# Mamba-2 mixer recast channel-major: decay by prefix sum and a DRAM broadcast, quadrant-packed dt, output and gating accumulated in transposed form

A Trainium2 kernel in Tile, reviewed for correctness before it was run.

## The reference

~~~python
import numpy as np
import jax
import jax.numpy as jnp
def _softmax(x, axis=-1):
    return jax.nn.softmax(x, axis=axis)
def _gelu(x):
    return jax.nn.gelu(x, approximate=True)
def _silu(x):
    return jax.nn.silu(x)
def _sigmoid(x):
    return jax.nn.sigmoid(x)
def _layernorm(x, axis=-1, eps=1e-05):
    m = jnp.mean(x, axis=axis, keepdims=True)
    v = jnp.var(x, axis=axis, keepdims=True)
    return (x - m) / jnp.sqrt(v + eps)
def _scatter_add(tgt, idx, src, axis=0):
    return tgt.at[idx].add(src)
def _segment_sum(src, seg, n):
    return jax.ops.segment_sum(src, seg, n)
kernel_name = 'mk_adaln_d1_jaxref_r4_6833bc'
def setup_inputs(seed: int=0):
    np.random.seed(seed)
    _w = jnp.asarray
    def _L0_attn_setup():
        import jax, jax.numpy as jnp
        import numpy as np
        D_MODEL = 256
        D_STATE = 128
        D_CONV = 4
        HEADDIM = 64
        EXPAND = 2
        NGROUPS = 1
        CHUNK = 64
        D_INNER = EXPAND * D_MODEL
        NHEADS = D_INNER // HEADDIM
        CONV_DIM = D_INNER + 2 * NGROUPS * D_STATE
        D_IN_PROJ = 2 * D_INNER + 2 * NGROUPS * D_STATE + NHEADS
        EPS = 1e-05
        def _causal_dwconv(x, w, b):
            xp = jnp.pad(x, ((0, 0), (D_CONV - 1, 0), (0, 0))).transpose(0, 2, 1)
            y = jax.lax.conv_general_dilated(xp, w[:, None, :], window_strides=(1,), padding='VALID', dimension_numbers=('NCH', 'OIH', 'NCH'), feature_group_count=w.shape[0])
            return y.transpose(0, 2, 1) + b
        def _ssd(x, dt, A, Bm, Cm):
            b, l, h, p = x.shape
            g, n = (Bm.shape[2], Bm.shape[3])
            nc = l // CHUNK
            xc = x.reshape(b, nc, CHUNK, h, p)
            dtc = dt.reshape(b, nc, CHUNK, h)
            Bc = jnp.repeat(Bm.reshape(b, nc, CHUNK, g, n), h // g, axis=3)
            Cc = jnp.repeat(Cm.reshape(b, nc, CHUNK, g, n), h // g, axis=3)
            dA = dtc * A
            dA_cs = jnp.cumsum(dA, axis=2)
            xt = xc * dtc[..., None]
            diff = dA_cs[:, :, :, None, :] - dA_cs[:, :, None, :, :]
            causal = jnp.tril(jnp.ones((CHUNK, CHUNK), bool))[None, None, :, :, None]
            Lmat = jnp.where(causal, jnp.exp(diff), 0.0)
            scores = jnp.einsum('bcihn,bcjhn->bcijh', Cc, Bc) * Lmat
            y_diag = jnp.einsum('bcijh,bcjhp->bcihp', scores, xt)
            decay_states = jnp.exp(dA_cs[:, :, -1:, :] - dA_cs)
            states = jnp.einsum('bcjhn,bcjh,bcjhp->bchpn', Bc, decay_states, xt)
            chunk_decay = jnp.exp(dA_cs[:, :, -1, :])
            def step(s_prev, inp):
                cd, st = inp
                return (cd[:, :, None, None] * s_prev + st, s_prev)
            init = jnp.zeros((b, h, p, n), x.dtype)
            _, prev_states = jax.lax.scan(step, init, (jnp.moveaxis(chunk_decay, 1, 0), jnp.moveaxis(states, 1, 0)))
            prev_states = jnp.moveaxis(prev_states, 0, 1)
            y_off = jnp.einsum('bcihn,bcih,bchpn->bcihp', Cc, jnp.exp(dA_cs), prev_states)
            return (y_diag + y_off).reshape(b, l, h, p)
        key = jax.random.key(seed)
        ks = jax.random.split(key, 9)
        B, L = (1, 1024)
        hidden_states = jax.random.normal(ks[0], (B, L, D_MODEL), jnp.float32)
        W_in = jax.random.normal(ks[1], (D_MODEL, D_IN_PROJ), jnp.float32) * D_MODEL ** (-0.5)
        conv_w = jax.random.normal(ks[2], (CONV_DIM, D_CONV), jnp.float32) * D_CONV ** (-0.5)
        conv_b = jnp.zeros((CONV_DIM,), jnp.float32)
        dt = jnp.exp(jax.random.uniform(ks[3], (NHEADS,), jnp.float32) * (np.log(0.1) - np.log(0.001)) + np.log(0.001))
        dt_bias = dt + jnp.log(-jnp.expm1(-dt))
        A_log = jnp.log(jax.random.uniform(ks[4], (NHEADS,), jnp.float32) * 15.0 + 1.0)
        D = jax.random.normal(ks[5], (NHEADS,), jnp.float32)
        norm_w = jnp.ones((D_INNER,), jnp.float32)
        W_out = jax.random.normal(ks[6], (D_INNER, D_MODEL), jnp.float32) * D_INNER ** (-0.5)
        return {'hidden_states': hidden_states, 'W_in': W_in, 'conv_w': conv_w, 'conv_b': conv_b, 'dt_bias': dt_bias, 'A_log': A_log, 'D': D, 'norm_w': norm_w, 'W_out': W_out}
    _L0_attn_in = _L0_attn_setup()
    def _L0_ffn_setup():
        import jax, jax.numpy as jnp
        import numpy as np
        THRESHOLD = 0.1
        key = jax.random.key(seed)
        k1, k2, k3 = jax.random.split(key, 3)
        B, S, D, E = (4, 1024, 256, 8)
        inputs = jax.random.normal(k1, (B, S, D), dtype=jnp.float32)
        gate_w = jax.random.normal(k2, (D, E), dtype=jnp.float32) * 0.02
        gate_b = jnp.zeros((E,), dtype=jnp.float32)
        expert_w = jax.random.normal(k3, (E, D, D), dtype=jnp.float32) * 0.02
        expert_b = jnp.zeros((E, D), dtype=jnp.float32)
        return {'inputs': inputs, 'gate_w': gate_w, 'gate_b': gate_b, 'expert_w': expert_w, 'expert_b': expert_b}
    _L0_ffn_in = _L0_ffn_setup()
    _L0_c = _w((lambda *s: np.random.randn(*s).astype(np.float32) * 0.05)(8, 256))
    _L0_wmod = _w((lambda *s: np.random.randn(*s).astype(np.float32) * 0.05)(256, 6 * 256) * 256 ** (-0.5))
    _d = {'L0_attn_hidden_states': _L0_attn_in['hidden_states'], 'L0_attn_W_in': _L0_attn_in['W_in'], 'L0_attn_conv_w': _L0_attn_in['conv_w'], 'L0_attn_conv_b': _L0_attn_in['conv_b'], 'L0_attn_dt_bias': _L0_attn_in['dt_bias'], 'L0_attn_A_log': _L0_attn_in['A_log'], 'L0_attn_D': _L0_attn_in['D'], 'L0_attn_norm_w': _L0_attn_in['norm_w'], 'L0_attn_W_out': _L0_attn_in['W_out'], 'L0_ffn_gate_w': _L0_ffn_in['gate_w'], 'L0_ffn_gate_b': _L0_ffn_in['gate_b'], 'L0_ffn_expert_w': _L0_ffn_in['expert_w'], 'L0_ffn_expert_b': _L0_ffn_in['expert_b'], 'L0_c': _L0_c, 'L0_wmod': _L0_wmod}
    _x0 = _d['L0_attn_hidden_states']
    _d['L0_attn_hidden_states'] = jax.random.normal(jax.random.fold_in(jax.random.key(seed), 1), (8, 2048, 256), dtype=_x0.dtype)
    del _x0
    return _d
def reference(L0_attn_hidden_states, L0_attn_W_in, L0_attn_conv_w, L0_attn_conv_b, L0_attn_dt_bias, L0_attn_A_log, L0_attn_D, L0_attn_norm_w, L0_attn_W_out, L0_ffn_gate_w, L0_ffn_gate_b, L0_ffn_expert_w, L0_ffn_expert_b, L0_c, L0_wmod):
    def _L0_attn_ref(hidden_states, W_in, conv_w, conv_b, dt_bias, A_log, D, norm_w, W_out):
        import jax, jax.numpy as jnp
        import numpy as np
        D_MODEL = 256
        D_STATE = 128
        D_CONV = 4
        HEADDIM = 64
        EXPAND = 2
        NGROUPS = 1
        CHUNK = 64
        D_INNER = EXPAND * D_MODEL
        NHEADS = D_INNER // HEADDIM
        CONV_DIM = D_INNER + 2 * NGROUPS * D_STATE
        D_IN_PROJ = 2 * D_INNER + 2 * NGROUPS * D_STATE + NHEADS
        EPS = 1e-05
        def _causal_dwconv(x, w, b):
            xp = jnp.pad(x, ((0, 0), (D_CONV - 1, 0), (0, 0))).transpose(0, 2, 1)
            y = jax.lax.conv_general_dilated(xp, w[:, None, :], window_strides=(1,), padding='VALID', dimension_numbers=('NCH', 'OIH', 'NCH'), feature_group_count=w.shape[0])
            return y.transpose(0, 2, 1) + b
        def _ssd(x, dt, A, Bm, Cm):
            b, l, h, p = x.shape
            g, n = (Bm.shape[2], Bm.shape[3])
            nc = l // CHUNK
            xc = x.reshape(b, nc, CHUNK, h, p)
            dtc = dt.reshape(b, nc, CHUNK, h)
            Bc = jnp.repeat(Bm.reshape(b, nc, CHUNK, g, n), h // g, axis=3)
            Cc = jnp.repeat(Cm.reshape(b, nc, CHUNK, g, n), h // g, axis=3)
            dA = dtc * A
            dA_cs = jnp.cumsum(dA, axis=2)
            xt = xc * dtc[..., None]
            diff = dA_cs[:, :, :, None, :] - dA_cs[:, :, None, :, :]
            causal = jnp.tril(jnp.ones((CHUNK, CHUNK), bool))[None, None, :, :, None]
            Lmat = jnp.where(causal, jnp.exp(diff), 0.0)
            scores = jnp.einsum('bcihn,bcjhn->bcijh', Cc, Bc) * Lmat
            y_diag = jnp.einsum('bcijh,bcjhp->bcihp', scores, xt)
            decay_states = jnp.exp(dA_cs[:, :, -1:, :] - dA_cs)
            states = jnp.einsum('bcjhn,bcjh,bcjhp->bchpn', Bc, decay_states, xt)
            chunk_decay = jnp.exp(dA_cs[:, :, -1, :])
            def step(s_prev, inp):
                cd, st = inp
                return (cd[:, :, None, None] * s_prev + st, s_prev)
            init = jnp.zeros((b, h, p, n), x.dtype)
            _, prev_states = jax.lax.scan(step, init, (jnp.moveaxis(chunk_decay, 1, 0), jnp.moveaxis(states, 1, 0)))
            prev_states = jnp.moveaxis(prev_states, 0, 1)
            y_off = jnp.einsum('bcihn,bcih,bchpn->bcihp', Cc, jnp.exp(dA_cs), prev_states)
            return (y_diag + y_off).reshape(b, l, h, p)
        b, l, _ = hidden_states.shape
        zxbcdt = hidden_states @ W_in
        z = zxbcdt[..., :D_INNER]
        xBC = zxbcdt[..., D_INNER:D_INNER + CONV_DIM]
        dt = zxbcdt[..., D_INNER + CONV_DIM:]
        xBC = jax.nn.silu(_causal_dwconv(xBC, conv_w, conv_b))
        x = xBC[..., :D_INNER].reshape(b, l, NHEADS, HEADDIM)
        Bm = xBC[..., D_INNER:D_INNER + NGROUPS * D_STATE].reshape(b, l, NGROUPS, D_STATE)
        Cm = xBC[..., D_INNER + NGROUPS * D_STATE:].reshape(b, l, NGROUPS, D_STATE)
        dt = jax.nn.softplus(dt + dt_bias)
        A = -jnp.exp(A_log)
        y = _ssd(x, dt, A, Bm, Cm) + x * D[None, None, :, None]
        y = y.reshape(b, l, D_INNER)
        y = y * jax.nn.silu(z)
        y = y * jax.lax.rsqrt(jnp.mean(y * y, axis=-1, keepdims=True) + EPS) * norm_w
        return y @ W_out
    def _L0_ffn_ref(inputs, gate_w, gate_b, expert_w, expert_b):
        import jax, jax.numpy as jnp
        import numpy as np
        THRESHOLD = 0.1
        d = inputs.shape[-1]
        x = inputs.reshape(-1, d)
        gate_logits = jax.nn.softmax(x @ gate_w + gate_b, axis=-1)
        selected = (gate_logits >= THRESHOLD).astype(x.dtype)
        weights = gate_logits * selected
        wsum = jnp.sum(weights, axis=-1, keepdims=True)
        weights = weights / jnp.where(wsum == 0, jnp.ones_like(wsum), wsum)
        E = expert_w.shape[0]
        out = jnp.zeros((x.shape[0], expert_w.shape[-1]), dtype=x.dtype)
        for e in range(E):
            out = out + weights[:, e:e + 1] * (x @ expert_w[e] + expert_b[e])
        return out.reshape(*inputs.shape[:-1], out.shape[-1])
    x = L0_attn_hidden_states
    mod = (_silu(L0_c) @ L0_wmod).reshape(L0_c.shape[0], 6, 1, -1)
    sa, ca, ga, sb, cb, gb = (mod[:, 0], mod[:, 1], mod[:, 2], mod[:, 3], mod[:, 4], mod[:, 5])
    ga = (2 * (ga >= 0) - 1) * jnp.maximum(jnp.abs(ga), 0.25)
    gb = (2 * (gb >= 0) - 1) * jnp.maximum(jnp.abs(gb), 0.25)
    h = _layernorm(x, axis=-1) * (1 + ca) + sa
    x = x + ga * _L0_attn_ref(h, L0_attn_W_in, L0_attn_conv_w, L0_attn_conv_b, L0_attn_dt_bias, L0_attn_A_log, L0_attn_D, L0_attn_norm_w, L0_attn_W_out)
    h = _layernorm(x, axis=-1) * (1 + cb) + sb
    x = x + gb * _L0_ffn_ref(h, L0_ffn_gate_w, L0_ffn_gate_b, L0_ffn_expert_w, L0_ffn_expert_b)
    return x
_drawn_inputs = setup_inputs
def setup_inputs(seed=0):
    import zlib
    import numpy as np
    out = dict(_drawn_inputs(seed))
    spreads = {'L0_attn_conv_b': (0.0, 0.1),
     'L0_attn_norm_w': (1.0, 0.2),
     'L0_ffn_gate_b': (0.0, 0.755),
     'L0_ffn_expert_b': (0.0, 0.735)}
    factors = {'L0_ffn_gate_w': 2.794}
    for name, (base, spread) in spreads.items():
        noise = np.random.default_rng([zlib.crc32(name.encode()), seed]).standard_normal(out[name].shape)
        drawn = base * np.exp(spread * noise) if base else spread * noise
        out[name] = jnp.asarray(drawn.astype(out[name].dtype))
    for name, factor in factors.items():
        out[name] = (out[name] * factor).astype(out[name].dtype)
    return out
~~~

## The kernel before

This version passed the check below.

~~~python
from contextlib import ExitStack
import concourse.bass as bass
import concourse.tile as tile
from concourse import mybir
from concourse.bass import ts
from concourse.masks import make_identity, make_lower_triangular, make_upper_triangular
from concourse._compat import with_exitstack
F32 = mybir.dt.float32
AF = mybir.ActivationFunctionType
ALU = mybir.AluOpType
AX = mybir.AxisListType
P = 128
D_STATE = 128
D_CONV = 4
HEADDIM = 64
THRESHOLD = 0.1
EPS = 1e-5
GATE_MIN = 0.25
@with_exitstack
def kernel_body(
    ctx: ExitStack,
    tc: tile.TileContext,
    x: bass.AP,
    w_in: bass.AP,
    conv_w: bass.AP,
    conv_b: bass.AP,
    dt_bias: bass.AP,
    a_log: bass.AP,
    d_skip: bass.AP,
    norm_w: bass.AP,
    w_out: bass.AP,
    gate_w: bass.AP,
    gate_b: bass.AP,
    expert_w: bass.AP,
    expert_b: bass.AP,
    cond: bass.AP,
    wmod: bass.AP,
    out: bass.AP,
):
    nc = tc.nc
    B, L, DM = x.shape
    NPROJ = w_in.shape[1]
    DI = w_out.shape[0]
    NH = dt_bias.shape[0]
    NE = gate_w.shape[1]
    CD = conv_w.shape[0]
    KD = DM // P
    MI = DI // P
    MC = CD // P
    MB, MCC = MI, MI + 1
    T = 512
    NC = T // P
    NSB = L // T
    HALO = D_CONV - 1
    assert D_STATE == P and L % T == 0 and DI == NH * HEADDIM and DI <= 512 and CD == DI + 2 * P
    n_names = [0]
    def new(pool, shape, tag, bufs=None):
        n_names[0] += 1
        kw = {} if bufs is None else {"bufs": bufs}
        return pool.tile(shape, F32, tag=tag, name=f"{tag}_{n_names[0]}", **kw)
    const = ctx.enter_context(tc.tile_pool(name="const", bufs=1))
    psum = ctx.enter_context(tc.tile_pool(name="psum", bufs=8, space=bass.MemoryType.PSUM))
    def bank():
        return new(psum, [P, 512], "bank")
    ident = new(const, [P, P], "ident")
    make_identity(nc, ident)
    upper = new(const, [P, P], "upper")
    make_upper_triangular(nc, upper, val=1.0, diag=True)
    slower = new(const, [P, P], "slower")
    make_lower_triangular(nc, slower, val=1.0, diag=False)
    ones = new(const, [P, P], "ones")
    nc.gpsimd.memset(ones, 1.0)
    neg_half = new(const, [P, NC], "neg_half")
    nc.gpsimd.memset(neg_half, -0.5)
    io = ctx.enter_context(tc.tile_pool(name="io", bufs=2))
    def load(b, s):
        xt = new(io, [P, NC, DM], "xt", bufs=3)
        nc.sync.dma_start(out=xt, in_=x[b, ts(s, T), :].rearrange("(c p) d -> p c d", p=P))
        return xt
    loaded = {0: load(0, 0)}
    mod_pp = new(const, [P, 4, KD, B], "mod_pp")
    ct = new(const, [P, KD, B], "ct")
    wgate = new(const, [P, KD, 2, DM], "wgate")
    with tc.tile_pool(name="setup", bufs=1) as setup:
        wpp = new(setup, [P, KD, 4, DM], "wpp")
        for n, part in enumerate((0, 1, 3, 4)):
            nc.sync.dma_start(
                out=wpp[:, :, n, :],
                in_=wmod[:, ts(part, DM)].rearrange("(k p) n -> p k n", p=P),
            )
        cond_sb = new(setup, [B, DM], "cond_sb")
        nc.scalar.dma_start(out=cond_sb, in_=cond)
        nc.scalar.activation(cond_sb, cond_sb, AF.Silu)
        for k in range(KD):
            ps = bank()
            nc.tensor.transpose(ps[:, :B], cond_sb[:, ts(k, P)], ident[:B, :B])
            nc.vector.tensor_copy(ct[:, k, :], ps[:, :B])
        for n in range(4):
            for d in range(KD):
                ps = bank()
                for k in range(KD):
                    nc.tensor.matmul(
                        ps[:, :B],
                        wpp[:, k, n, ts(d, P)],
                        ct[:, k, :],
                        start=(k == 0),
                        stop=(k == KD - 1),
                    )
                nc.vector.tensor_scalar(
                    mod_pp[:, n, d, :], ps[:, :B], float(n % 2), None, ALU.add
                )
    w_in_sb = new(const, [P, KD, NPROJ], "w_in_sb")
    nc.sync.dma_start(out=w_in_sb, in_=w_in.rearrange("(k p) n -> p k n", p=P))
    conv_w_sb = new(const, [P, MC, D_CONV], "conv_w_sb")
    conv_b_sb = new(const, [P, MC], "conv_b_sb")
    wo_n = new(const, [P, MI, DM], "wo_n")
    norm_sb = new(const, [P, MI], "norm_sb")
    gate_w_sb = new(const, [P, KD, NE], "gate_w_sb")
    with nc.allow_non_contiguous_dma(reason="small vectors, a channel per partition"):
        nc.scalar.dma_start(out=conv_w_sb, in_=conv_w.rearrange("(m p) k -> p m k", p=P))
        nc.scalar.dma_start(out=conv_b_sb, in_=conv_b.rearrange("(m p) -> p m", p=P))
        nc.scalar.dma_start(out=norm_sb, in_=norm_w.rearrange("(m p) -> p m", p=P))
    nc.scalar.dma_start(out=gate_w_sb, in_=gate_w.rearrange("(k p) e -> p k e", p=P))
    heads = {}
    for name, v in (("dt_bias", dt_bias), ("a_log", a_log), ("d_skip", d_skip), ("gate_b", gate_b)):
        t = new(const, [P, v.shape[0]], name)
        nc.scalar.dma_start(out=t, in_=v.partition_broadcast(P))
        heads[name] = t
    for g, part in enumerate((2, 5)):
        nc.sync.dma_start(
            out=wgate[:, :, g, :],
            in_=wmod[:, ts(part, DM)].rearrange("(k p) n -> p k n", p=P),
        )
    nc.sync.dma_start(out=wo_n, in_=w_out.rearrange("(m p) o -> p m o", p=P))
    we_sb = new(const, [P, KD, NE, DM], "we_sb")
    for e in range(NE):
        nc.sync.dma_start(
            out=we_sb[:, :, e, :], in_=expert_w[e].rearrange("(k p) o -> p k o", p=P)
        )
    eb_sb = new(const, [NE, DM], "eb_sb")
    nc.scalar.dma_start(out=eb_sb, in_=expert_b)
    a_neg = new(const, [P, NH], "a_neg")
    nc.scalar.activation(a_neg, heads["a_log"], AF.Exp)
    nc.vector.tensor_scalar(a_neg, a_neg, -1.0, None, ALU.mult)
    for m in range(MI):
        nc.gpsimd.tensor_scalar(
            wo_n[:, m, :], wo_n[:, m, :], norm_sb[:, m : m + 1], None, ALU.mult
        )
    pb = ctx.enter_context(tc.tile_pool(name="per_batch", bufs=2))
    blk = ctx.enter_context(tc.tile_pool(name="block", bufs=2))
    chk = ctx.enter_context(tc.tile_pool(name="chunk", bufs=2))
    sml = ctx.enter_context(tc.tile_pool(name="small", bufs=2))
    def batch_gates(b):
        rows = new(pb, [P, KD, P], "rows", bufs=1)
        nc.vector.tensor_copy(rows, ct[:, :, b : b + 1].to_broadcast([P, KD, P]))
        ps = bank()
        for k in range(KD):
            nc.tensor.matmul(
                ps, rows[:, k, :], wgate[:, k].rearrange("p g n -> p (g n)"),
                start=(k == 0), stop=(k == KD - 1),
            )
        sign = new(chk, [P, 2 * DM], "conv")
        gates = new(pb, [P, 2, DM], "gates")
        gf = gates.rearrange("p g n -> p (g n)")
        nc.vector.tensor_scalar(sign, ps, 0.0, 2.0, ALU.is_ge, ALU.mult)
        nc.vector.tensor_scalar(gf, ps, -1.0, None, ALU.mult)
        nc.vector.scalar_tensor_tensor(gf, ps, GATE_MIN, gf, ALU.max, ALU.max)
        nc.vector.scalar_tensor_tensor(gf, sign, -1.0, gf, ALU.add, ALU.mult)
        wo = new(pb, [P, MI, DM], "wo")
        nc.gpsimd.tensor_mul(wo, wo_n, gates[:, 0:1, :].to_broadcast([P, MI, DM]))
        return wo, gates[:, 1:2, :]
    def inv_sqrt(res, src, scale):
        n = res.shape[1]
        nc.gpsimd.tensor_scalar(res, src, scale, EPS, ALU.mult, ALU.add)
        nc.gpsimd.tensor_tensor(res, res, neg_half[:, :n], ALU.pow)
    def normed(src):
        stats = new(sml, [P, NC, 6], "stats")
        mv = new(sml, [P, NC, 2], "mv")
        for c in range(NC):
            nc.vector.bn_stats(stats[:, c, :], src[:, c, :])
            nc.vector.bn_aggr(mv[:, c, :], stats[:, c, :])
        rstd = new(sml, [P, NC], "rstd")
        inv_sqrt(rstd, mv[:, :, 1], 1.0)
        xn = new(blk, [P, NC, DM], "xn")
        for c in range(NC):
            nc.vector.tensor_scalar(
                xn[:, c, :], src[:, c, :], mv[:, c, 0:1], rstd[:, c : c + 1],
                ALU.subtract, ALU.mult,
            )
        return xn
    def modulated(xn, b, half):
        ht = new(blk, [P, KD, T], "ht")
        for d in range(KD):
            ps = bank()
            for c in range(NC):
                nc.tensor.transpose(ps[:, ts(c, P)], xn[:, c, ts(d, P)], ident)
            nc.scalar.activation(
                ht[:, d, :], ps, AF.Identity,
                bias=mod_pp[:, 2 * half, d, b : b + 1],
                scale=mod_pp[:, 2 * half + 1, d, b : b + 1],
            )
        return ht
    def project(b, xt, halo, done):
        ht = modulated(normed(xt), b, 0)
        yield
        if halo is None:
            halo = new(blk, [P, MC, HALO], "halo")
            nc.gpsimd.memset(halo, 0.0)
        next_halo = new(blk, [P, MC, HALO], "halo")
        xbc = new(blk, [P, MC, T], "xbc")
        for m in range(MC):
            ps = bank()
            for k in range(KD):
                nc.tensor.matmul(
                    ps, w_in_sb[:, k, DI + m * P : DI + (m + 1) * P], ht[:, k, :],
                    start=(k == 0), stop=(k == KD - 1),
                )
            raw = new(chk, [P, HALO + T], "raw", bufs=3)
            nc.gpsimd.tensor_copy(raw[:, 0:HALO], halo[:, m, :])
            nc.scalar.copy(raw[:, HALO:], ps)
            nc.gpsimd.tensor_copy(next_halo[:, m, :], raw[:, T:])
            acc = new(chk, [P, T], "conv")
            nc.vector.tensor_scalar(
                acc, raw[:, 0:T], conv_w_sb[:, m, 0:1], conv_b_sb[:, m : m + 1],
                ALU.mult, ALU.add,
            )
            for k in range(1, D_CONV):
                nc.vector.scalar_tensor_tensor(
                    acc, raw[:, k : k + T], conv_w_sb[:, m, k : k + 1], acc,
                    ALU.mult, ALU.add,
                )
            nc.scalar.activation(xbc[:, m, :], acc, AF.Silu)
            yield
        dt_ps = bank()
        for c in range(NC):
            for k in range(KD):
                nc.tensor.matmul(
                    dt_ps[:, ts(c, NH)], ht[:, k, ts(c, P)], w_in_sb[:, k, DI + CD : NPROJ],
                    start=(k == 0), stop=(k == KD - 1),
                )
        dtv = new(sml, [P, NC, NH], "dtv")
        nc.vector.tensor_add(
            dtv,
            dt_ps[:, : NC * NH].rearrange("p (c h) -> p c h", h=NH),
            heads["dt_bias"][:, None, :].to_broadcast([P, NC, NH]),
        )
        zs = new(blk, [P, NC, DI], "zs")
        done.update(halo=next_halo, rest=(xbc, zs, dtv))
        yield
        for c in range(NC):
            ps = bank()
            for k in range(KD):
                nc.tensor.matmul(
                    ps[:, :DI], ht[:, k, ts(c, P)], w_in_sb[:, k, 0:DI],
                    start=(k == 0), stop=(k == KD - 1),
                )
            nc.scalar.activation(zs[:, c, :], ps[:, :DI], AF.Silu)
            yield
    def per_head(t):
        return t.unsqueeze(2).to_broadcast([P, NH, HEADDIM])
    def by_head(t):
        return t.rearrange("p (h d) -> p h d", d=HEADDIM)
    def mix(s, xt, xbc, zs, dtv, wo, carry):
        e = new(sml, [P, NC, NH], "sp_e")
        u = new(sml, [P, NC, NH], "sp_u")
        ln = new(sml, [P, NC, NH], "sp_l")
        dt = new(sml, [P, NC, NH], "dt")
        da = new(sml, [P, NC, NH], "da")
        nc.vector.scalar_tensor_tensor(e, dtv, -1.0, dtv, ALU.mult, ALU.min)
        nc.scalar.activation(e, e, AF.Exp)
        nc.vector.tensor_scalar(u, e, 1.0, None, ALU.add)
        nc.scalar.activation(ln, u, AF.Ln)
        nc.vector.scalar_tensor_tensor(u, u, 1.0, e, ALU.subtract, ALU.subtract)
        nc.vector.scalar_tensor_tensor(dt, dtv, 0.0, ln, ALU.max, ALU.add)
        nc.vector.tensor_sub(dt, dt, u)
        nc.vector.tensor_mul(da, dt, a_neg[:, None, :].to_broadcast([P, NC, NH]))
        yield
        NCH = NC * NH
        daf = da.rearrange("p c h -> p (c h)")
        dec_ps = bank()
        for n, lhs in enumerate((slower, upper, ones)):
            nc.tensor.matmul(dec_ps[:, ts(n, NCH)], lhs, daf, start=True, stop=True)
        dec = new(sml, [P, 3, NC, NH], "dec")
        nc.scalar.activation(
            dec.rearrange("p n c h -> p (n c h)"), dec_ps[:, : 3 * NCH], AF.Exp
        )
        yield
        g = new(blk, [P, NC, DI], "g", bufs=1)
        ssq = new(sml, [P, NC], "ssq")
        def within(c):
            tok = ts(c, P)
            bt, ct_ = xbc[:, MB, tok], xbc[:, MCC, tok]
            x_ps = bank()
            for m in range(MI):
                nc.tensor.transpose(x_ps[:, ts(m, P)], xbc[:, m, tok], ident)
            b_ps = bank()
            nc.tensor.transpose(b_ps[:, :P], bt, ident)
            nc.tensor.matmul(b_ps[:, P : 2 * P], bt, ct_, start=True, stop=True)
            xdt = new(chk, [P, DI], "xdt")
            nc.vector.tensor_tensor(
                by_head(xdt), by_head(x_ps[:, :DI]), per_head(dt[:, c, :]), ALU.mult
            )
            xd = new(chk, [P, DI], "xd")
            nc.vector.tensor_tensor(
                by_head(xd), by_head(x_ps[:, :DI]), per_head(heads["d_skip"]), ALU.mult
            )
            bm = new(chk, [P, P], "bm")
            nc.scalar.copy(bm, b_ps[:, :P])
            sm = new(chk, [P, P], "sm")
            nc.vector.tensor_mul(sm, b_ps[:, P : 2 * P], upper)
            seg = new(chk, [P, NH, P], "seg")
            nc.gpsimd.tensor_tensor(
                seg,
                da[:, c, :].unsqueeze(2).to_broadcast([P, NH, P]),
                upper[:, None, :].to_broadcast([P, NH, P]),
                ALU.mult,
            )
            w = new(chk, [P, NH, P], "w")
            hb = 512 // P
            for n in range(NH // hb):
                ps = bank()
                nc.tensor.matmul(
                    ps, slower, seg[:, ts(n, hb), :].rearrange("p h i -> p (h i)"),
                    start=True, stop=True,
                )
                nc.scalar.activation(
                    w[:, ts(n, hb), :].rearrange("p h i -> p (h i)"), ps, AF.Exp
                )
            nc.vector.tensor_tensor(
                w, w, sm[:, None, :].to_broadcast([P, NH, P]), ALU.mult
            )
            return xdt, xd, bm, w
        chunks = [within(0)]
        yield
        for c in range(NC):
            if c + 1 < NC:
                chunks.append(within(c + 1))
            xdt, xd, bm, w = chunks.pop(0)
            state = carry.get("state")
            y_ps = bank()
            for h in range(NH):
                nc.tensor.matmul(
                    y_ps[:, ts(h, HEADDIM)], w[:, h, :], xdt[:, ts(h, HEADDIM)],
                    start=True, stop=True,
                )
            y = new(chk, [P, DI], "y")
            if state is not None:
                off_ps = bank()
                nc.tensor.matmul(
                    off_ps[:, :DI], xbc[:, MCC, ts(c, P)], state, start=True, stop=True
                )
                nc.vector.tensor_tensor(
                    by_head(y), by_head(off_ps[:, :DI]), per_head(dec[:, 1, c, :]), ALU.mult
                )
                nc.gpsimd.tensor_add(y, y, xd)
                nc.vector.tensor_add(y, y_ps[:, :DI], y)
            else:
                nc.vector.tensor_add(y, y_ps[:, :DI], xd)
            if s < NSB - 1 or c < NC - 1:
                xdec = new(chk, [P, DI], "xdec")
                nc.gpsimd.tensor_tensor(
                    by_head(xdec), by_head(xdt), per_head(dec[:, 0, c, :]), ALU.mult
                )
                st_ps = bank()
                nc.tensor.matmul(st_ps[:, :DI], bm, xdec, start=True, stop=True)
                after = new(blk, [P, DI], "state", bufs=3)
                if state is None:
                    nc.vector.tensor_copy(after, st_ps[:, :DI])
                else:
                    nc.gpsimd.tensor_tensor(
                        by_head(after), by_head(state), per_head(dec[:, 2, c, :]), ALU.mult
                    )
                    nc.vector.tensor_add(after, st_ps[:, :DI], after)
                carry["state"] = after
            nc.vector.tensor_mul(g[:, c, :], y, zs[:, c, :])
            sq = new(chk, [P, DI], "sq", bufs=1)
            nc.scalar.activation(sq, g[:, c, :], AF.Square, accum_out=ssq[:, c : c + 1])
            yield
        rs = new(sml, [P, NC], "rs")
        inv_sqrt(rs, ssq, 1.0 / DI)
        x1 = new(io, [P, NC, DM], "x1")
        def turned(c):
            t_ps = bank()
            for m in range(MI):
                nc.tensor.transpose(t_ps[:, ts(m, P)], g[:, c, ts(m, P)], ident)
            gt = new(chk, [P, MI, P], "gt")
            nc.scalar.copy(gt.rearrange("p m t -> p (m t)"), t_ps[:, :DI])
            return gt
        after_norm = [turned(0)]
        yield
        for c in range(NC):
            if c + 1 < NC:
                after_norm.append(turned(c + 1))
            gt = after_norm.pop(0)
            o_ps = bank()
            for m in range(MI):
                nc.tensor.matmul(
                    o_ps[:, :DM], gt[:, m, :], wo[:, m, :], start=(m == 0), stop=(m == MI - 1)
                )
            nc.vector.scalar_tensor_tensor(
                x1[:, c, :], o_ps[:, :DM], rs[:, c : c + 1], xt[:, c, :], ALU.mult, ALU.add
            )
            carry["x1"] = x1
            yield
    def over(t):
        return t.unsqueeze(2).to_broadcast([P, NC, NE])
    def experts(b, s, x1, gate):
        xn = normed(x1)
        yield
        ht = modulated(xn, b, 1)
        lg_ps = bank()
        for c in range(NC):
            for k in range(KD):
                nc.tensor.matmul(
                    lg_ps[:, ts(c, NE)], ht[:, k, ts(c, P)], gate_w_sb[:, k, :],
                    start=(k == 0), stop=(k == KD - 1),
                )
        yield
        lg = new(sml, [P, NC, NE], "lg")
        red = new(sml, [P, NC], "red")
        wsum = new(sml, [P, NC], "wsum")
        nc.vector.tensor_add(
            lg,
            lg_ps[:, : NC * NE].rearrange("p (c e) -> p c e", e=NE),
            heads["gate_b"][:, None, :].to_broadcast([P, NC, NE]),
        )
        nc.vector.tensor_reduce(red, lg, AX.X, ALU.max)
        nc.vector.tensor_sub(lg, lg, over(red))
        nc.scalar.activation(lg, lg, AF.Exp)
        nc.vector.tensor_reduce(red, lg, AX.X, ALU.add)
        nc.vector.reciprocal(red, red)
        nc.vector.tensor_mul(lg, lg, over(red))
        wt = new(sml, [P, NC, NE], "wt")
        nc.vector.scalar_tensor_tensor(wt, lg, THRESHOLD, lg, ALU.is_ge, ALU.mult)
        nc.vector.tensor_reduce(wsum, wt, AX.X, ALU.add)
        nc.vector.scalar_tensor_tensor(wsum, wsum, 0.0, wsum, ALU.is_equal, ALU.add)
        nc.vector.reciprocal(wsum, wsum)
        nc.vector.tensor_mul(wt, wt, over(wsum))
        yield
        wt_ps = bank()
        for c in range(NC):
            nc.tensor.transpose(wt_ps[:NE, ts(c, P)], wt[:, c, :], ident)
        wtt = new(sml, [NE, T], "wtt")
        nc.vector.tensor_copy(wtt, wt_ps[:NE, :])
        yield
        res = new(io, [P, NC, DM], "res")
        per = 512 // DM
        for c in range(NC):
            ps = bank()
            nc.tensor.matmul(ps[:, :DM], wtt[:, ts(c, P)], eb_sb, start=True, stop=True)
            nc.scalar.copy(res[:, c, :], ps[:, :DM])
            for n in range(NE // per):
                ps = bank()
                for k in range(KD):
                    nc.tensor.matmul(
                        ps, ht[:, k, ts(c, P)],
                        we_sb[:, k, ts(n, per), :].rearrange("p e o -> p (e o)"),
                        start=(k == 0), stop=(k == KD - 1),
                    )
                for q in range(per):
                    e = n * per + q
                    nc.vector.scalar_tensor_tensor(
                        res[:, c, :], ps[:, ts(q, DM)], wt[:, c, e : e + 1], res[:, c, :],
                        ALU.mult, ALU.add,
                    )
            yield
        nc.gpsimd.tensor_mul(res, res, gate.to_broadcast([P, NC, DM]))
        nc.gpsimd.tensor_add(res, res, x1)
        nc.sync.dma_start(
            out=out[b, ts(s, T), :].rearrange("(c p) d -> p c d", p=P), in_=res
        )
    order = [(b, s) for b in range(B) for s in range(NSB)]
    gated, done = {}, {"halo": None}
    def start_project(n):
        if n >= len(order):
            return iter(())
        b, s = order[n]
        if n + 1 < len(order):
            loaded[n + 1] = load(*order[n + 1])
        if s == 0:
            gated[b] = batch_gates(b)
            done["halo"] = None
        return project(b, loaded[n], done["halo"], done)
    def start_mix(n):
        b, s = order[n]
        if s == 0:
            carry.pop("state", None)
        return mix(s, loaded.pop(n), *done["rest"], gated[b][0], carry)
    def step(stage, times=1):
        for _ in range(times):
            next(stage, None)
    def drain(stage):
        for _ in stage:
            pass
    carry = {}
    proj, ffn = start_project(0), iter(())
    drain(proj)
    seq = start_mix(0)
    step(seq, 3)
    for n in range(len(order)):
        b, s = order[n]
        proj = start_project(n + 1)
        for c in range(NC):
            step(ffn)
            step(seq)
            if c == 1:
                step(proj)
        drain(ffn)
        step(seq)
        for c in range(NC):
            step(proj, 2 if c < NC - 1 else 1)
            step(seq)
        drain(seq)
        ffn = experts(b, s, carry.pop("x1"), gated[b][1])
        step(ffn)
        step(proj, 2)
        if n + 1 < len(order):
            seq = start_mix(n + 1)
            step(seq)
        step(ffn)
        drain(proj)
        step(ffn)
        step(seq, 2)
        step(ffn)
    drain(ffn)
_INS = [
    "L0_attn_hidden_states", "L0_attn_W_in", "L0_attn_conv_w", "L0_attn_conv_b",
    "L0_attn_dt_bias", "L0_attn_A_log", "L0_attn_D", "L0_attn_norm_w", "L0_attn_W_out",
    "L0_ffn_gate_w", "L0_ffn_gate_b", "L0_ffn_expert_w", "L0_ffn_expert_b", "L0_c", "L0_wmod",
]
def kernel(**inputs):
    import numpy as _np
    import concourse.bacc as _bacc
    import concourse.tile as _tile
    from concourse import mybir as _mybir
    from concourse.bass_utils import run_bass_kernel_spmd as _run
    nc = _bacc.Bacc("TRN2", target_bir_lowering=False, num_devices=1)
    arrays, args = {}, []
    for name in _INS:
        a = _np.ascontiguousarray(inputs[name])
        arrays[f"in_{name}_dram"] = a
        args.append(
            nc.dram_tensor(
                f"in_{name}_dram", a.shape, _mybir.dt.from_np(a.dtype), kind="ExternalInput"
            ).ap()
        )
    shape = inputs[_INS[0]].shape
    args.append(nc.dram_tensor("out_0_dram", shape, F32, kind="ExternalOutput").ap())
    with _tile.TileContext(nc) as tc:
        kernel_body(tc, *args)
    r = _run(nc, [arrays], core_ids=[0])
    return r.results[0]["out_0_dram"]
~~~

## The change

The mixer keeps its output, gate and skip term with channels on partitions, so the transposes before the output projection go away and the carried-state term accumulates in the same PSUM bank as the in-chunk term. Step sizes for all four chunks of a block sit in one 128-partition tile, one chunk per 32-partition quadrant. One scan then gives every cumulative decay. The cumulative rows go through a DRAM tile, come back broadcast over all partitions, and feed ScalarE exponentials that replace the segment-sum matmuls. Some buffer counts are lowered to make room.

~~~diff
--- before.py
+++ after.py
@@ -2,9 +2,9 @@
 import concourse.bass as bass
 import concourse.tile as tile
 from concourse import mybir
 from concourse.bass import ts
-from concourse.masks import make_identity, make_lower_triangular, make_upper_triangular
+from concourse.masks import make_identity, make_upper_triangular
 from concourse._compat import with_exitstack
 F32 = mybir.dt.float32
 AF = mybir.ActivationFunctionType
 ALU = mybir.AluOpType
@@ -51,9 +51,10 @@
     T = 512
     NC = T // P
     NSB = L // T
     HALO = D_CONV - 1
-    assert D_STATE == P and L % T == 0 and DI == NH * HEADDIM and DI <= 512 and CD == DI + 2 * P
+    QD = P // NC
+    assert NH <= QD and NH == 2 * MI and D_STATE == P and L % T == 0 and DI == NH * HEADDIM and DI <= 512 and CD == DI + 2 * P
     n_names = [0]
     def new(pool, shape, tag, bufs=None):
         n_names[0] += 1
         kw = {} if bufs is None else {"bufs": bufs}
@@ -65,17 +66,15 @@
     ident = new(const, [P, P], "ident")
     make_identity(nc, ident)
     upper = new(const, [P, P], "upper")
     make_upper_triangular(nc, upper, val=1.0, diag=True)
-    slower = new(const, [P, P], "slower")
-    make_lower_triangular(nc, slower, val=1.0, diag=False)
     ones = new(const, [P, P], "ones")
     nc.gpsimd.memset(ones, 1.0)
     neg_half = new(const, [P, NC], "neg_half")
     nc.gpsimd.memset(neg_half, -0.5)
     io = ctx.enter_context(tc.tile_pool(name="io", bufs=2))
     def load(b, s):
-        xt = new(io, [P, NC, DM], "xt", bufs=3)
+        xt = new(io, [P, NC, DM], "xt")
         nc.sync.dma_start(out=xt, in_=x[b, ts(s, T), :].rearrange("(c p) d -> p c d", p=P))
         return xt
     loaded = {0: load(0, 0)}
     mod_pp = new(const, [P, 4, KD, B], "mod_pp")
@@ -121,12 +120,23 @@
         nc.scalar.dma_start(out=conv_b_sb, in_=conv_b.rearrange("(m p) -> p m", p=P))
         nc.scalar.dma_start(out=norm_sb, in_=norm_w.rearrange("(m p) -> p m", p=P))
     nc.scalar.dma_start(out=gate_w_sb, in_=gate_w.rearrange("(k p) e -> p k e", p=P))
     heads = {}
-    for name, v in (("dt_bias", dt_bias), ("a_log", a_log), ("d_skip", d_skip), ("gate_b", gate_b)):
-        t = new(const, [P, v.shape[0]], name)
-        nc.scalar.dma_start(out=t, in_=v.partition_broadcast(P))
+    t = new(const, [P, NE], "gate_b")
+    nc.scalar.dma_start(out=t, in_=gate_b.partition_broadcast(P))
+    heads["gate_b"] = t
+    for name, v in (("dt_bias", dt_bias), ("a_log", a_log)):
+        t = new(const, [P, 1], name)
+        nc.gpsimd.memset(t, 0.0)
+        for c in range(NC):
+            nc.scalar.dma_start(out=t[c * QD : c * QD + NH, :], in_=v.unsqueeze(1))
         heads[name] = t
+    d_ch = new(const, [P, MI], "d_ch")
+    for q in range(2):
+        nc.scalar.dma_start(
+            out=d_ch[ts(q, HEADDIM), :],
+            in_=d_skip.rearrange("(m q) -> q m", q=2)[q].partition_broadcast(HEADDIM),
+        )
     for g, part in enumerate((2, 5)):
         nc.sync.dma_start(
             out=wgate[:, :, g, :],
             in_=wmod[:, ts(part, DM)].rearrange("(k p) n -> p k n", p=P),
@@ -138,9 +148,12 @@
             out=we_sb[:, :, e, :], in_=expert_w[e].rearrange("(k p) o -> p k o", p=P)
         )
     eb_sb = new(const, [NE, DM], "eb_sb")
     nc.scalar.dma_start(out=eb_sb, in_=expert_b)
-    a_neg = new(const, [P, NH], "a_neg")
+    w_dt = new(const, [P, KD, QD], "w_dt")
+    nc.gpsimd.memset(w_dt, 0.0)
+    nc.gpsimd.tensor_copy(w_dt[:, :, :NH], w_in_sb[:, :, DI + CD : NPROJ])
+    a_neg = new(const, [P, 1], "a_neg")
     nc.scalar.activation(a_neg, heads["a_log"], AF.Exp)
     nc.vector.tensor_scalar(a_neg, a_neg, -1.0, None, ALU.mult)
     for m in range(MI):
         nc.gpsimd.tensor_scalar(
@@ -149,8 +162,9 @@
     pb = ctx.enter_context(tc.tile_pool(name="per_batch", bufs=2))
     blk = ctx.enter_context(tc.tile_pool(name="block", bufs=2))
     chk = ctx.enter_context(tc.tile_pool(name="chunk", bufs=2))
     sml = ctx.enter_context(tc.tile_pool(name="small", bufs=2))
+    dram = ctx.enter_context(tc.tile_pool(name="dram", bufs=2, space=bass.MemoryType.DRAM))
     def batch_gates(b):
         rows = new(pb, [P, KD, P], "rows", bufs=1)
         nc.vector.tensor_copy(rows, ct[:, :, b : b + 1].to_broadcast([P, KD, P]))
         ps = bank()
@@ -214,9 +228,9 @@
                 nc.tensor.matmul(
                     ps, w_in_sb[:, k, DI + m * P : DI + (m + 1) * P], ht[:, k, :],
                     start=(k == 0), stop=(k == KD - 1),
                 )
-            raw = new(chk, [P, HALO + T], "raw", bufs=3)
+            raw = new(chk, [P, HALO + T], "raw")
             nc.gpsimd.tensor_copy(raw[:, 0:HALO], halo[:, m, :])
             nc.scalar.copy(raw[:, HALO:], ps)
             nc.gpsimd.tensor_copy(next_halo[:, m, :], raw[:, T:])
             acc = new(chk, [P, T], "conv")
@@ -231,172 +245,160 @@
                 )
             nc.scalar.activation(xbc[:, m, :], acc, AF.Silu)
             yield
         dt_ps = bank()
-        for c in range(NC):
-            for k in range(KD):
+        for k in range(KD):
+            for c in range(NC):
                 nc.tensor.matmul(
-                    dt_ps[:, ts(c, NH)], ht[:, k, ts(c, P)], w_in_sb[:, k, DI + CD : NPROJ],
-                    start=(k == 0), stop=(k == KD - 1),
-                )
-        dtv = new(sml, [P, NC, NH], "dtv")
-        nc.vector.tensor_add(
-            dtv,
-            dt_ps[:, : NC * NH].rearrange("p (c h) -> p c h", h=NH),
-            heads["dt_bias"][:, None, :].to_broadcast([P, NC, NH]),
-        )
-        zs = new(blk, [P, NC, DI], "zs")
+                    dt_ps[ts(c, QD), :P], w_dt[:, k, :], ht[:, k, ts(c, P)],
+                    start=(k == 0), stop=(k == KD - 1), skip_group_check=True,
+                )
+        dtv = new(sml, [P, P], "dtv")
+        nc.vector.tensor_scalar(dtv, dt_ps[:, :P], heads["dt_bias"], None, ALU.add)
+        zs = new(blk, [P, MI, T], "zs")
         done.update(halo=next_halo, rest=(xbc, zs, dtv))
         yield
-        for c in range(NC):
+        for m in range(MI):
             ps = bank()
             for k in range(KD):
                 nc.tensor.matmul(
-                    ps[:, :DI], ht[:, k, ts(c, P)], w_in_sb[:, k, 0:DI],
+                    ps, w_in_sb[:, k, ts(m, P)], ht[:, k, :],
                     start=(k == 0), stop=(k == KD - 1),
                 )
-            nc.scalar.activation(zs[:, c, :], ps[:, :DI], AF.Silu)
+            nc.scalar.activation(zs[:, m, :], ps, AF.Silu)
             yield
     def per_head(t):
         return t.unsqueeze(2).to_broadcast([P, NH, HEADDIM])
     def by_head(t):
         return t.rearrange("p (h d) -> p h d", d=HEADDIM)
     def mix(s, xt, xbc, zs, dtv, wo, carry):
-        e = new(sml, [P, NC, NH], "sp_e")
-        u = new(sml, [P, NC, NH], "sp_u")
-        ln = new(sml, [P, NC, NH], "sp_l")
-        dt = new(sml, [P, NC, NH], "dt")
-        da = new(sml, [P, NC, NH], "da")
+        e = new(sml, [P, P], "sp_e", bufs=1)
+        u = new(sml, [P, P], "sp_u", bufs=1)
+        ln = new(sml, [P, P], "sp_l", bufs=1)
+        dt = new(sml, [P, P], "dt")
         nc.vector.scalar_tensor_tensor(e, dtv, -1.0, dtv, ALU.mult, ALU.min)
         nc.scalar.activation(e, e, AF.Exp)
         nc.vector.tensor_scalar(u, e, 1.0, None, ALU.add)
         nc.scalar.activation(ln, u, AF.Ln)
         nc.vector.scalar_tensor_tensor(u, u, 1.0, e, ALU.subtract, ALU.subtract)
         nc.vector.scalar_tensor_tensor(dt, dtv, 0.0, ln, ALU.max, ALU.add)
         nc.vector.tensor_sub(dt, dt, u)
-        nc.vector.tensor_mul(da, dt, a_neg[:, None, :].to_broadcast([P, NC, NH]))
-        yield
-        NCH = NC * NH
-        daf = da.rearrange("p c h -> p (c h)")
-        dec_ps = bank()
-        for n, lhs in enumerate((slower, upper, ones)):
-            nc.tensor.matmul(dec_ps[:, ts(n, NCH)], lhs, daf, start=True, stop=True)
-        dec = new(sml, [P, 3, NC, NH], "dec")
-        nc.scalar.activation(
-            dec.rearrange("p n c h -> p (n c h)"), dec_ps[:, : 3 * NCH], AF.Exp
-        )
-        yield
-        g = new(blk, [P, NC, DI], "g", bufs=1)
-        ssq = new(sml, [P, NC], "ssq")
+        yield
+        cs = new(sml, [P, P], "cs")
+        nc.vector.tensor_scalar(u, dt, a_neg, None, ALU.mult)
+        nc.vector.tensor_tensor_scan(cs, ones, u, 0.0, ALU.mult, ALU.add)
+        cs_d = new(dram, [P, P], "cs_d")
+        nc.sync.dma_start(out=cs_d, in_=cs)
+        spread = []
+        for c in range(NC):
+            wide = new(chk, [P, NH, P], "wide")
+            nc.sync.dma_start(
+                out=wide, in_=cs_d[c * QD : c * QD + NH, :].partition_broadcast(P)
+            )
+            spread.append(wide)
+        nc.scalar.activation(e, cs, AF.Exp, bias=cs[:, P - 1 : P], scale=-1.0)
+        t_ps = bank()
+        for n, t in enumerate((dt, cs, e)):
+            nc.tensor.transpose(t_ps[:, ts(n, P)], t, ident)
+        tok_major = new(sml, [P, 3, NC, NH], "tok_major")
+        turned = t_ps[:, : 3 * P].rearrange("p (n c q) -> p n c q", n=3, q=QD)
+        for n, sign in enumerate((1.0, -1.0, 1.0)):
+            nc.vector.tensor_scalar(
+                tok_major[:, n], turned[:, n, :, :NH], sign, None, ALU.mult
+            )
+        xd = new(blk, [P, MI, T], "xd", bufs=1)
+        for m in range(MI):
+            nc.scalar.activation(xd[:, m, :], xbc[:, m, :], AF.Copy, scale=d_ch[:, m : m + 1])
+        yield
+        g = new(blk, [P, MI, T], "g", bufs=1)
+        ms = new(sml, [P, NC], "ms")
         def within(c):
             tok = ts(c, P)
             bt, ct_ = xbc[:, MB, tok], xbc[:, MCC, tok]
+            wide = spread[c]
             x_ps = bank()
             for m in range(MI):
                 nc.tensor.transpose(x_ps[:, ts(m, P)], xbc[:, m, tok], ident)
             b_ps = bank()
             nc.tensor.transpose(b_ps[:, :P], bt, ident)
             nc.tensor.matmul(b_ps[:, P : 2 * P], bt, ct_, start=True, stop=True)
             xdt = new(chk, [P, DI], "xdt")
             nc.vector.tensor_tensor(
-                by_head(xdt), by_head(x_ps[:, :DI]), per_head(dt[:, c, :]), ALU.mult
-            )
-            xd = new(chk, [P, DI], "xd")
-            nc.vector.tensor_tensor(
-                by_head(xd), by_head(x_ps[:, :DI]), per_head(heads["d_skip"]), ALU.mult
+                by_head(xdt), by_head(x_ps[:, :DI]), per_head(tok_major[:, 0, c, :]), ALU.mult
             )
             bm = new(chk, [P, P], "bm")
             nc.scalar.copy(bm, b_ps[:, :P])
             sm = new(chk, [P, P], "sm")
             nc.vector.tensor_mul(sm, b_ps[:, P : 2 * P], upper)
-            seg = new(chk, [P, NH, P], "seg")
+            w = new(chk, [P, NH, P], "w")
+            for h in range(NH):
+                nc.scalar.activation(
+                    w[:, h, :], wide[:, h, :], AF.Exp, bias=tok_major[:, 1, c, h : h + 1]
+                )
+            nc.vector.scalar_tensor_tensor(
+                w, w, 1.0, sm[:, None, :].to_broadcast([P, NH, P]), ALU.min, ALU.mult
+            )
+            up_to = new(chk, [P, NH, P], "up_to")
+            nc.scalar.activation(up_to, wide, AF.Exp)
             nc.gpsimd.tensor_tensor(
-                seg,
-                da[:, c, :].unsqueeze(2).to_broadcast([P, NH, P]),
-                upper[:, None, :].to_broadcast([P, NH, P]),
-                ALU.mult,
-            )
-            w = new(chk, [P, NH, P], "w")
-            hb = 512 // P
-            for n in range(NH // hb):
-                ps = bank()
-                nc.tensor.matmul(
-                    ps, slower, seg[:, ts(n, hb), :].rearrange("p h i -> p (h i)"),
-                    start=True, stop=True,
-                )
-                nc.scalar.activation(
-                    w[:, ts(n, hb), :].rearrange("p h i -> p (h i)"), ps, AF.Exp
-                )
-            nc.vector.tensor_tensor(
-                w, w, sm[:, None, :].to_broadcast([P, NH, P]), ALU.mult
-            )
-            return xdt, xd, bm, w
+                wide, up_to, ct_[:, None, :].to_broadcast([P, NH, P]), ALU.mult
+            )
+            return xdt, bm, w, up_to, wide
         chunks = [within(0)]
         yield
         for c in range(NC):
             if c + 1 < NC:
                 chunks.append(within(c + 1))
-            xdt, xd, bm, w = chunks.pop(0)
+            xdt, bm, w, up_to, cw = chunks.pop(0)
+            tok = ts(c, P)
             state = carry.get("state")
             y_ps = bank()
-            for h in range(NH):
-                nc.tensor.matmul(
-                    y_ps[:, ts(h, HEADDIM)], w[:, h, :], xdt[:, ts(h, HEADDIM)],
-                    start=True, stop=True,
-                )
-            y = new(chk, [P, DI], "y")
-            if state is not None:
-                off_ps = bank()
-                nc.tensor.matmul(
-                    off_ps[:, :DI], xbc[:, MCC, ts(c, P)], state, start=True, stop=True
-                )
-                nc.vector.tensor_tensor(
-                    by_head(y), by_head(off_ps[:, :DI]), per_head(dec[:, 1, c, :]), ALU.mult
-                )
-                nc.gpsimd.tensor_add(y, y, xd)
-                nc.vector.tensor_add(y, y_ps[:, :DI], y)
-            else:
-                nc.vector.tensor_add(y, y_ps[:, :DI], xd)
+            parts = [(xdt, w)] if state is None else [(xdt, w), (state, cw)]
+            for n, (lhs, rhs) in enumerate(parts):
+                for h in range(NH):
+                    m, q = divmod(h, 2)
+                    nc.tensor.matmul(
+                        y_ps[ts(q, HEADDIM), ts(m, P)], lhs[:, ts(h, HEADDIM)], rhs[:, h, :],
+                        start=(n == 0 and m == 0), stop=(n == len(parts) - 1),
+                        skip_group_check=True,
+                    )
+            y = y_ps.rearrange("p (m t) -> p m t", m=MI)
+            nc.vector.tensor_tensor(y, y, xd[:, :, tok], ALU.add)
+            nc.vector.tensor_tensor(g[:, :, tok], y, zs[:, :, tok], ALU.mult)
             if s < NSB - 1 or c < NC - 1:
                 xdec = new(chk, [P, DI], "xdec")
                 nc.gpsimd.tensor_tensor(
-                    by_head(xdec), by_head(xdt), per_head(dec[:, 0, c, :]), ALU.mult
+                    by_head(xdec), by_head(xdt), per_head(tok_major[:, 2, c, :]), ALU.mult
                 )
                 st_ps = bank()
                 nc.tensor.matmul(st_ps[:, :DI], bm, xdec, start=True, stop=True)
                 after = new(blk, [P, DI], "state", bufs=3)
                 if state is None:
                     nc.vector.tensor_copy(after, st_ps[:, :DI])
                 else:
                     nc.gpsimd.tensor_tensor(
-                        by_head(after), by_head(state), per_head(dec[:, 2, c, :]), ALU.mult
+                        by_head(after), by_head(state), per_head(up_to[:, :, P - 1]), ALU.mult
                     )
                     nc.vector.tensor_add(after, st_ps[:, :DI], after)
                 carry["state"] = after
-            nc.vector.tensor_mul(g[:, c, :], y, zs[:, c, :])
-            sq = new(chk, [P, DI], "sq", bufs=1)
-            nc.scalar.activation(sq, g[:, c, :], AF.Square, accum_out=ssq[:, c : c + 1])
+            sq = new(chk, [P, MI, P], "sq", bufs=1)
+            nc.scalar.activation(sq, g[:, :, tok], AF.Square)
+            nc.gpsimd.tensor_add(sq[:, 0:2, :], sq[:, 0:2, :], sq[:, 2:4, :])
+            nc.gpsimd.tensor_add(sq[:, 0, :], sq[:, 0, :], sq[:, 1, :])
+            s_ps = bank()
+            nc.tensor.matmul(s_ps[:, 0:1], sq[:, 0, :], ones[:, 0:1], start=True, stop=True)
+            nc.vector.tensor_scalar(ms[:, c : c + 1], s_ps[:, 0:1], 1.0 / DI, None, ALU.mult)
             yield
         rs = new(sml, [P, NC], "rs")
-        inv_sqrt(rs, ssq, 1.0 / DI)
+        inv_sqrt(rs, ms, 1.0)
         x1 = new(io, [P, NC, DM], "x1")
-        def turned(c):
-            t_ps = bank()
-            for m in range(MI):
-                nc.tensor.transpose(t_ps[:, ts(m, P)], g[:, c, ts(m, P)], ident)
-            gt = new(chk, [P, MI, P], "gt")
-            nc.scalar.copy(gt.rearrange("p m t -> p (m t)"), t_ps[:, :DI])
-            return gt
-        after_norm = [turned(0)]
-        yield
-        for c in range(NC):
-            if c + 1 < NC:
-                after_norm.append(turned(c + 1))
-            gt = after_norm.pop(0)
+        yield
+        for c in range(NC):
             o_ps = bank()
             for m in range(MI):
                 nc.tensor.matmul(
-                    o_ps[:, :DM], gt[:, m, :], wo[:, m, :], start=(m == 0), stop=(m == MI - 1)
+                    o_ps[:, :DM], g[:, m, ts(c, P)], wo[:, m, :],
+                    start=(m == 0), stop=(m == MI - 1),
                 )
             nc.vector.scalar_tensor_tensor(
                 x1[:, c, :], o_ps[:, :DM], rs[:, c : c + 1], xt[:, c, :], ALU.mult, ALU.add
             )
@@ -511,17 +513,18 @@
             step(proj, 2 if c < NC - 1 else 1)
             step(seq)
         drain(seq)
         ffn = experts(b, s, carry.pop("x1"), gated[b][1])
-        step(ffn)
-        step(proj, 2)
         if n + 1 < len(order):
             seq = start_mix(n + 1)
             step(seq)
         step(ffn)
+        step(proj, 2)
+        step(seq)
+        step(ffn)
         drain(proj)
         step(ffn)
-        step(seq, 2)
+        step(seq)
         step(ffn)
     drain(ffn)
 _INS = [
     "L0_attn_hidden_states", "L0_attn_W_in", "L0_attn_conv_w", "L0_attn_conv_b",
~~~

## The check

The check is the build for the chip, then a run in the instruction-level simulator with its race detector on. The run must end, and the outputs must be finite and agree with the reference within bounds. The ways it can end:

A. it passes
B. a data race: two accesses to the same memory (SBUF, PSUM or DRAM) that nothing orders, a PSUM bank conflict among them
C. a semaphore race: a wait that different increments can meet, or an increment or clear that is not ordered with a wait and can change what the wait sees
D. deadlock or hang: instructions wait on each other for ever, whether the build finds the cycle, the simulator stops, or the run times out
E. NaN or inf turns up in an output or on the way
F. wrong values: finite, but they differ from the reference by more than the check allows
G. a read of memory that was never written or still holds another tile's data, or an access out of bounds
H. the build refuses the kernel: no space, an operand or instruction that the hardware rules do not allow, or a check of the builder such as low-precision accumulation
I. the chip stops the program with an error

## The review, before the run

Sizes: DM=256, DI=512, NH=8, MI=4, NC=4, QD=32, NSB=4, 32 blocks. The new assert holds (8 <= 32, 8 == 2*4).

**PSUM flags.**
- `dt_ps[ts(c, QD), :P]` starts at 0/32/64/96 with M=32. The Trainium skill's PSUM page limits a start's clear to the bank and the quadrants written. Interleaving k=0 and k=1 over c therefore never clears another group's bits, and all 128 rows are written before `dtv` reads them.
- For `y_ps`, `start=(n == 0 and m == 0)` fires for h=0 (quadrants 0–1) and h=1 (quadrants 2–3). Each clears the whole bank there. Later m overwrite on clear bits, and the state pass then adds.
- Order rests on one PE queue and same-bank tracking. DVE writes the bank only after the last matmul, with one PSUM input and fp32 output.

**Slots.**
- `xt` has two slots while three blocks overlap. `load(n+2)` waits for the final `x1` read of block n. Nothing in mix(n) needs block n+2, and project(n+2) comes later in code.
- `wide` has four tiles on two slots, all written before any is read. `wide` 2 waits for chunk 0's last use of `wide` 0. Chunk 0 needs only `wide` 0, and within(1) needs only `wide` 1. There is no cycle, even if the sync queue keeps code order.
- `xdt`, `w`, `up_to`: within(c+1) runs while chunk c is live, so two slots suffice.
- `xd`, `g` and `sp_*` with one buffer: mix(n) is drained before mix(n+1) starts.
- Every bank except `lg_ps` is read within its own step; `lg_ps` waits only over a few others.

**Step counts.** mix still yields 3+4+1+4. Projection takes 1+2+2+2+1=8 steps, so `done["rest"]` exists before `start_mix(n+1)`. experts still gets four steps at the tail.

**DRAM round trip.** `cs_d` is a pool tile, so the write and the four reads are tracked. Rows `c * QD : c * QD + NH` match the dt layout.

**Layouts.**
- Channel (2m+q)*64+d maps to partition q*64+d, column block m. This agrees with `xbc`, `zs` and `d_ch`.
- `turned` gives [token, n, c, h].
- `w[j,h,i]` is exp(cs_i − cs_j), and `up_to[:, :, P - 1]` is the chunk decay.
- The square sum over four m slabs, then a ones matmul, totals 512 channels.

**Uninitialised reads.** `w_dt`, `dt_bias` and `a_log` are zeroed first. Pad rows give dt≈0.69 and cs down to about −89, so every exponential there is finite.

**Space.** With 32-byte padding: const 38,432, io 24,576, per_batch 13,312, block 80,064, chunk 45,120, small 10,560. The sum is 212,064 bytes. The Trainium skill's SBUF page leaves about 208 KiB (212,992). It fits with under 1 KiB spare.

**Least trusted place.** `w[:, h, :], wide[:, h, :], AF.Exp` also evaluates i<j, where cs_i − cs_j is positive. With A up to 16 and mean dt near 0.15 the difference can pass 88.7, so Exp can write inf. `ALU.min` with 1.0 clips it before the multiply by the masked `sm`, so 1·0=0 and no NaN forms. The old code never made an inf. This fails only if the simulator rejects a non-finite intermediate.

**Other build doubts.** The `d_ch` load has a last-dim stride of 2 outside `allow_non_contiguous_dma`. There are also a matmul output at partition 96 and the `skip_group_check` keyword. The TensorE page accepts 96 as a column tile. Nothing shown says the strided load is refused.

**Numerics.** cs may reach a few hundred, so differences carry about 1e-5 to 1e-4. A few expert-threshold flips are possible, but the effect is small.

Chances: A 0.48, B 0.03, C 0.01, D 0.04, E 0.20, F 0.06, G 0.03, H 0.14, I 0.01.

Forecast: A

## The result

The version produced NaN or inf.

~~~text
NonfiniteError: dt.float32@wide_82_371_set+768:[[1024, 128], [1, 128]]_acted has 1481 nonfinite elements, 9.039306640625%
~~~

## The repair

A later version passed the same check. Against the failing version:

~~~diff
--- before.py
+++ after.py
@@ -152,9 +152,8 @@
     w_dt = new(const, [P, KD, QD], "w_dt")
     nc.gpsimd.memset(w_dt, 0.0)
     nc.gpsimd.tensor_copy(w_dt[:, :, :NH], w_in_sb[:, :, DI + CD : NPROJ])
-    a_neg = new(const, [P, 1], "a_neg")
-    nc.scalar.activation(a_neg, heads["a_log"], AF.Exp)
-    nc.vector.tensor_scalar(a_neg, a_neg, -1.0, None, ALU.mult)
+    a_pos = new(const, [P, 1], "a_pos")
+    nc.scalar.activation(a_pos, heads["a_log"], AF.Exp)
     for m in range(MI):
         nc.gpsimd.tensor_scalar(
             wo_n[:, m, :], wo_n[:, m, :], norm_sb[:, m : m + 1], None, ALU.mult
@@ -284,18 +283,20 @@
         nc.vector.tensor_sub(dt, dt, u)
         yield
         cs = new(sml, [P, P], "cs")
-        nc.vector.tensor_scalar(u, dt, a_neg, None, ALU.mult)
+        nc.vector.tensor_scalar(u, dt, a_pos, None, ALU.mult)
         nc.vector.tensor_tensor_scan(cs, ones, u, 0.0, ALU.mult, ALU.add)
         cs_d = new(dram, [P, P], "cs_d")
         nc.sync.dma_start(out=cs_d, in_=cs)
         spread = []
         for c in range(NC):
-            wide = new(chk, [P, NH, P], "wide")
+            wide = new(chk, [P, 2, NH, P], "wide")
             nc.sync.dma_start(
-                out=wide, in_=cs_d[c * QD : c * QD + NH, :].partition_broadcast(P)
+                out=wide[:, 0], in_=cs_d[c * QD : c * QD + NH, :].partition_broadcast(P)
             )
             spread.append(wide)
-        nc.scalar.activation(e, cs, AF.Exp, bias=cs[:, P - 1 : P], scale=-1.0)
+        whole = new(sml, [P, 1], "whole")
+        nc.vector.tensor_scalar(whole, cs[:, P - 1 : P], -1.0, None, ALU.mult)
+        nc.scalar.activation(e, cs, AF.Exp, bias=whole)
         t_ps = bank()
         for n, t in enumerate((dt, cs, e)):
             nc.tensor.transpose(t_ps[:, ts(n, P)], t, ident)
@@ -329,20 +330,19 @@
             nc.scalar.copy(bm, b_ps[:, :P])
             sm = new(chk, [P, P], "sm")
             nc.vector.tensor_mul(sm, b_ps[:, P : 2 * P], upper)
-            w = new(chk, [P, NH, P], "w")
             for h in range(NH):
                 nc.scalar.activation(
-                    w[:, h, :], wide[:, h, :], AF.Exp, bias=tok_major[:, 1, c, h : h + 1]
-                )
-            nc.vector.scalar_tensor_tensor(
-                w, w, 1.0, sm[:, None, :].to_broadcast([P, NH, P]), ALU.min, ALU.mult
-            )
-            up_to = new(chk, [P, NH, P], "up_to")
-            nc.scalar.activation(up_to, wide, AF.Exp)
+                    wide[:, 1, h, :], wide[:, 0, h, :], AF.Relu,
+                    bias=tok_major[:, 1, c, h : h + 1],
+                )
+            nc.scalar.activation(wide, wide, AF.Exp, scale=-1.0)
+            up_to, w = wide[:, 0], wide[:, 1]
+            nc.vector.tensor_tensor(w, w, sm[:, None, :].to_broadcast([P, NH, P]), ALU.mult)
+            cw = new(chk, [P, NH, P], "cw")
             nc.gpsimd.tensor_tensor(
-                wide, up_to, ct_[:, None, :].to_broadcast([P, NH, P]), ALU.mult
-            )
-            return xdt, bm, w, up_to, wide
+                cw, up_to, ct_[:, None, :].to_broadcast([P, NH, P]), ALU.mult
+            )
+            return xdt, bm, w, up_to, cw
         chunks = [within(0)]
         yield
         for c in range(NC):
~~~

## Which parts matter

Each of these was run through the same check:

- only the part of the repair at lines 293 to 298 (from `wide = new(chk, [P, NH, P], "wide")`) of the failing version: was refused by the build ("AssertionError: activation free size mismatch: AP[0] has 128 elements per partition, AP[1] has 1024 elements per partition /   line 503, in kernel_body: step(seq, 3) /   line 495, in step: next(stage, None)")
- only the part of the repair at lines 332 to 345 (from `w = new(chk, [P, NH, P], "w")`) of the failing version: was refused by the build ("IndexError: too many indices for AP: access pattern is 3-dimensional, but 4 were indexed /   line 500, in kernel_body: step(seq, 3) /   line 492, in step: next(stage, None)")
- the repair without its part at lines 293 to 298 (from `wide = new(chk, [P, NH, P], "wide")`) of the failing version: was refused by the build ("IndexError: too many indices for AP: access pattern is 3-dimensional, but 4 were indexed /   line 499, in kernel_body: step(seq, 3) /   line 491, in step: next(stage, None)")
- the repair without its part at lines 332 to 345 (from `w = new(chk, [P, NH, P], "w")`) of the failing version: was refused by the build ("AssertionError: activation free size mismatch: AP[0] has 128 elements per partition, AP[1] has 1024 elements per partition /   line 502, in kernel_body: step(seq, 3) /   line 494, in step: next(stage, None)")

## Why

The fault is the order of two operations in `within(c)`. The exponential comes first:

`w[:, h, :], wide[:, h, :], AF.Exp, bias=tok_major[:, 1, c, h : h + 1]`

The clamp comes second, in `w, w, 1.0, sm[:, None, :].to_broadcast([P, NH, P]), ALU.min, ALU.mult`.

`wide[:, h, i]` holds the prefix sum cs_i on every partition. The bias on partition j is −cs_j, because the sign list `(1.0, -1.0, 1.0)` negates `cs`. With `a_neg`, cs falls as the token index grows. For i ≥ j the exponent is at most 0. For i < j, the half that `upper` later masks, it is positive and grows with the distance. Above about 88.7 an fp32 exponential is inf.

The message fits this instruction. The view `+768:[[1024, 128], [1, 128]]` has a row of 1024 = 8·128 elements, and offset 768 is 6·128, so it is `wide[:, 6, :]`, head 6. The other Exp that reads `wide` covers all 1024 elements. Counting calls of `new` in order, number 81 is `cs_d` and number 82 is the first `wide`: chunk 0 of block 0. So the fault shows at the very start of the work.

The count fits too: 1481 of 16384 is the printed 9.04 %, and only 8128 pairs have i < j. If every token added the same step, pairs at least 74 apart number 54·55/2 = 1485. That means about 1.2 per token (88.7/74), plausible for a rate up to 16 times a step near 0.1.

NaN entering through `wide` or the bias does not fit. It would fill whole columns or rows and leave (128−r)(128−c) = 14903 finite elements. But 14903 = 7·2129 with 2129 prime, so no such r and c exist.

The old kernel could not do this. It summed masked `seg` against `slower`, which gives an empty sum, exponent 0, wherever i < j.

In the repair the clamp moves before the exponential. `AF.Relu` with bias −cs_j computes max(cs_i − cs_j, 0). Then `nc.scalar.activation(wide, wide, AF.Exp, scale=-1.0)` takes the exponential of a non-positive number. For i < j it yields 1, which `sm` multiplies by zero, the same value the `ALU.min` gave. For i ≥ j it yields the true decay. This is a cure: no inf is formed anywhere in `w`.

`a_pos` and the `u` line belong to it in this form. Relu keeps the positive side, so cs must rise for the causal half to survive. `whole` with `bias=whole` restates the decay to the chunk's end under the new sign; the exponent of the old form, exp(cs_last − cs_t), was already non-positive.

The doubled `wide` lets one Exp serve both `w` and `up_to`, and `cw` gets its own tile since `wide` now holds both. These are layout and do not touch the fault. The tags `wide`, `w` and `up_to` took 24576 bytes over two slots; `wide` and `cw` take the same.

The runs of parts isolate nothing. All four were refused by the build, because one part changes the shape of `wide` and the other indexes the new shape. They show that the two parts depend on each other, not which line cures. That rests on the arithmetic above and on the whole repair passing. A smaller repair, subtracting on VectorE and taking the minimum with 0 before the Exp, is not run.

The evidence does not settle how many other heads or chunks overflow, nor whether the failing version's outputs would have been within bounds.

## On a chip

Probably only the checker objects: by the code, `ALU.min` with 1.0 turns each overflowed element into 1 and the masked `sm` then multiplies it by 0, so no output would carry the inf. This rests on the code alone; no chip run is shown, and it assumes that ScalarE's Exp gives inf or a large number there, not NaN, and that VectorE's min handles inf in the ordinary way.

## The review in hindsight

The review named the cause and chose another letter. Under the least trusted place it quoted the right instruction, saw that cs_i − cs_j is positive for i < j, and said that the difference "can pass 88.7, so Exp can write inf". It also noted that "The old code never made an inf."

It reasoned that "`ALU.min` with 1.0 clips it before the multiply by the masked `sm`, so 1·0=0 and no NaN forms", and added: "This fails only if the simulator rejects a non-finite intermediate." Neither statement is contradicted, and the second names what happened. What went wrong is the weight: E got 0.20 and A 0.48. Case E is worded as NaN or inf "in an output or on the way", and an inf written into `w` is on the way.

The size was also left at "can" there, although the paragraph on numerics says that "cs may reach a few hundred". With the review's own figures, a rate of 16 and a mean step of 0.15, one 128-token chunk decays by about 307, more than three times the limit. Overflow was to be expected at the high-rate heads from the first chunk on.

The remaining findings were not contradicted. The repaired version keeps the PSUM start flags, the slot counts of the tags that remain, the strided `d_ch` load and the outputs at partition 96, and it passes.

## What to carry to other kernels

When a masked segment sum is replaced by a difference of prefix sums, work out the exponent in the half that the mask will discard, with the largest rate and a full chunk length. Clamp the argument before the exponential, not the result after it: the simulator stops at a non-finite activation result even where the next instruction would clip it. Decode the view in the message: here its offset named the head and its element count told the two Exp instructions apart.
